# A change to a kernel

A Trainium2 kernel in raw Bass. Each change is traced through the code before it is run; then its result is given, and at the end why.

## The inputs

From the reference program:

~~~python
kernel_name = 'mk_conv_preact_d1_conv_nchw64_r2_faa51e'
_drawn_inputs = setup_inputs
def setup_inputs(seed: int=0):
    np.random.seed(seed)
    _w = jnp.asarray
    def _rec_inputs():
        import jax
        import jax.numpy as jnp
        _gk = jax.random.key(seed)
        x = 7.22e-05 + 1 * jax.random.normal(jax.random.fold_in(_gk, 1), (32, 32, 32, 32), jnp.float32)
        return x
    x = _rec_inputs()
    def _L0_conv_setup():
        import jax, jax.numpy as jnp
        import numpy as np
        PS = 8
        E = 8
        def patchify(x, ps):
            B, C, h, w = x.shape
            nv, nh = (h // ps, w // ps)
            xp = jnp.pad(x, ((0, 0), (0, 0), (1, 1), (1, 1)))
            k = ps + 2
            iv = jnp.arange(nv)[:, None] * ps + jnp.arange(k)[None, :]
            ih = jnp.arange(nh)[:, None] * ps + jnp.arange(k)[None, :]
            win = xp[:, :, iv[:, None, :, None], ih[None, :, None, :]]
            return win.reshape(B * nv * nh, C, k, k)
        def unpatchify(y, h, w, ps):
            y = y[:, :, 1:-1, 1:-1]
            nv, nh = (h // ps, w // ps)
            C = y.shape[1]
            p = y.reshape(-1, C, nv * nh, ps * ps)
            B = p.shape[0]
            p = p.transpose(0, 1, 3, 2)
            p = p.reshape(B, C, ps, ps, nv, nh)
            p = p.transpose(0, 1, 4, 2, 5, 3)
            return p.reshape(B, C, h, w)
        key = jax.random.key(seed)
        k1, k2, k3 = jax.random.split(key, 3)
        C = 32
        x = jax.random.normal(k1, (32, C, 32, 32), dtype=jnp.float32)
        Wg = jax.random.normal(k2, (C, E), dtype=jnp.float32) * 0.05
        bg = jnp.zeros((E,), dtype=jnp.float32)
        Wexp = jax.random.normal(k3, (E, C, C, 3, 3), dtype=jnp.float32) * 0.05
        bexp = jnp.zeros((E, C), dtype=jnp.float32)
        return {'x': x, 'Wg': Wg, 'bg': bg, 'Wexp': Wexp, 'bexp': bexp}
    _L0_conv_all = _L0_conv_setup()
    _L0_conv_in = {k: v for k, v in _L0_conv_all.items() if k in ('Wg', 'bg', 'Wexp', 'bexp')}
    del _L0_conv_all
    return {'x': x, 'L0_conv_Wg': _L0_conv_in['Wg'], 'L0_conv_bg': _L0_conv_in['bg'], 'L0_conv_Wexp': _L0_conv_in['Wexp'], 'L0_conv_bexp': _L0_conv_in['bexp']}
def setup_inputs(seed=0):
    import zlib
    import numpy as np
    out = dict(_drawn_inputs(seed))
    spreads = {'L0_conv_bg': (0.0, 0.1), 'L0_conv_bexp': (0.0, 0.8)}
    factors = {}
    for name, (base, spread) in spreads.items():
        noise = np.random.default_rng([zlib.crc32(name.encode()), seed]).standard_normal(out[name].shape)
        drawn = base * np.exp(spread * noise) if base else spread * noise
        out[name] = jnp.asarray(drawn.astype(out[name].dtype))
    for name, factor in factors.items():
        out[name] = (out[name] * factor).astype(out[name].dtype)
    return out
~~~

## The kernel

This version passes the check below.

~~~python
from contextlib import ExitStack
import concourse.bass as bass
from concourse import mybir
B, C, H, W = 32, 32, 32, 32
E, TAPS, PS = 8, 3, 8
NB = 5
NP = NB * NB
GI, GROUPS = 4, B // 4
GN = GI * NP
PIX = PS * PS
WIN = PS + 2
PITCH = NB * PS + 2
KROWS = PS * WIN
KC = TAPS * C + 1
NW = TAPS * C
WG = C // 16
PARTS = 3
LOT, LOTS = NB, NP // NB
CH = 5
CHUNKS = [(t, min(CH, NW - t)) for t in range(0, NW, CH)]
WARM_UP = 10
C_ID, C_OWN, C_PATCH, C_CODE, C_END = 0, 128, 256, 256 + NP, 384 + NP
ROUTING_AT = {0: "turn", 1: "logits", 6: "select"}
def group_order(has_next):
    chunks = [("chunk", c) for c in range(len(CHUNKS))] if has_next else []
    order = []
    for n in range(NP):
        order.append(("conv", n))
        if has_next and n in ROUTING_AT:
            order.append((ROUTING_AT[n],))
        if n > max(ROUTING_AT) and len(chunks) > 3:
            order.append(chunks.pop(0))
        if n >= LOT and n % LOT == 3:
            order.append(("blocks", n // LOT - 1))
    order.append(("blocks", LOTS - 1))
    order += chunks
    return order + [("channels", 0), ("channels", 1)]
def build(nc, x, wg, bg, wexp, bexp, consts, out):
    fp32, bf16 = mybir.dt.float32, mybir.dt.bfloat16
    ALU, ACT, AX = mybir.AluOpType, mybir.ActivationFunctionType, mybir.AxisListType
    with ExitStack() as ctx:
        def sb(name, shape, dt=fp32):
            return ctx.enter_context(nc.sbuf_tensor(name, shape, dt))
        def bank(name, banks=1):
            return ctx.enter_context(nc.psum_tensor(name, [128, 512 * banks], fp32))
        def sem(name):
            return ctx.enter_context(nc.semaphore(name))
        XG = [sb(f"XG{u}", [128, GN, KROWS]) for u in range(2)]
        WS = [sb(f"WS{u}", [128, GN, NW]) for u in range(2)]
        XR = [sb(f"XR{u}", [128, GI, 256]) for u in range(2)]
        XN = sb("XN", [128, PITCH * PITCH])
        WIND = sb("WIND", [128, NP * WIN * WIN])
        Y = sb("Y", [PIX, GI, NP * C])
        Z = [sb(f"Z{i}", [128, LOT, PIX]) for i in range(2)]
        KEPT = sb("KEPT", [64, GI, 4, C * 4])
        WP = sb("WP", [128, C, TAPS, KC], bf16)
        BT = sb("BT", [128, WG])
        CONST = sb("CONST", [128, C_END])
        IDB = sb("IDB", [128, 128], bf16)
        WGT = sb("WGT", [C, E])
        BG = sb("BG", [128, E])
        STATS = sb("STATS", [128, GROUPS, 12])
        MV = sb("MV", [128, GROUPS, 2])
        VAR, ROOT, RSTD, NEWT = (sb(n, [128, GROUPS]) for n in ("VAR", "ROOT", "RSTD", "NEWT"))
        SUMS = sb("SUMS", [128, NP])
        FEAT = [sb(f"FEAT{u}", [128, C]) for u in range(2)]
        FEATT = sb("FEATT", [C, GN])
        LOGIT, LMINUS, LEXP, LCODE = (sb(n, [128, E]) for n in ("LOGIT", "LMINUS", "LEXP", "LCODE"))
        LMAX, LSUM, LPICK, PROB = (sb(n, [128, 1]) for n in ("LMAX", "LSUM", "LPICK", "PROB"))
        HOT = sb("HOT", [128, 128], bf16)
        PSEL = sb("PSEL", [128, NP])
        HOTT = sb("HOTT", [128, GN], bf16)
        PB = [sb(f"PB{u}", [128, NP]) for u in range(2)]
        XALL = WS[1][:].rearrange("p n w -> p (n w)")[:, 0:GROUPS * H * W].rearrange("p (g f) -> p g f", g=GROUPS)
        XC = WIND[:, 0:H * W]
        ident = CONST[:, C_ID:C_ID + 128]
        WROW = WG * TAPS * KC
        spare = XG[1][:].rearrange("p n k -> p (n k)")
        WR = spare[:, 0:WG * C * 9]
        W0 = spare[:, 1024:1024 + WROW]
        WPART = spare[:, 2048:2048 + PARTS * WROW // 2].bitcast(bf16).rearrange("p (t f) -> p t f", t=PARTS)
        conv_bank = [bank(f"conv_bank{i}") for i in range(2)]
        chunk_bank = [bank(f"chunk_bank{i}") for i in range(2)]
        channels_bank = [bank(f"channels_bank{i}") for i in range(2)]
        blocks_bank = bank("blocks_bank", 2)
        parts_dram = nc.dram_tensor("weight_parts", (PARTS, 128, WROW), bf16).ap()
        windows_dram = [nc.dram_tensor(f"windows{u}", (GI * C * NP, WIN * WIN), fp32).ap() for u in range(2)]
        sums_dram = [nc.dram_tensor(f"sums{u}", (GI * C, NP), fp32).ap() for u in range(2)]
        x_loaded = [sem(f"x_loaded{g}") for g in range(GROUPS)]
        xc_loaded = sem("xc_loaded")
        w_loaded, bias_loaded, small_loaded = sem("w_loaded"), sem("bias_loaded"), sem("small_loaded")
        parts_split, parts_written, wp_loaded = sem("parts_split"), sem("parts_written"), sem("wp_loaded")
        pads_set = sem("pads_set")
        chain = sem("chain")
        var_ready, root_ready, normalised = sem("var_ready"), sem("root_ready"), sem("normalised")
        windows_ready, windows_written = sem("windows_ready"), sem("windows_written")
        sums_ready, sums_written, feat_loaded = sem("sums_ready"), sem("sums_written"), sem("feat_loaded")
        xg_loaded = [sem(f"xg_loaded{u}") for u in range(2)]
        residual_loaded = [sem(f"residual_loaded{u}") for u in range(2)]
        turned, feat_ready, logits_done = sem("turned"), sem("feat_ready"), sem("logits_done")
        centred, exp_done = sem("centred"), sem("exp_done")
        onehot_ready, select_done, select_copied = sem("onehot_ready"), sem("select_done"), sem("select_copied")
        chunk_done, chunk_copied = sem("chunk_done"), sem("chunk_copied")
        conv_done, z_ready = sem("conv_done"), sem("z_ready")
        blocks_done, blocks_copied = sem("blocks_done"), sem("blocks_copied")
        pool_go, pe_go, kept_ready = sem("pool_go"), sem("pe_go"), sem("kept_ready")
        channels_done, out_ready, out_stored = sem("channels_done"), sem("out_ready"), sem("out_stored")
        NCH = len(CHUNKS)
        x_rows = x.rearrange("(g b) c h w -> g (b c) (h w)", b=GI)
        x_rows_all = x.rearrange("b c h w -> (b c) (h w)")
        x_quarters = x.rearrange("b c (v r) w -> (c v) b (r w)", v=4)
        out_quarters = out.rearrange("b c (v r) w -> (c v) b (r w)", v=4)
        block = ctx.enter_context(nc.Block())
        @block.sync
        def _(sp):
            sp.dma_start(XALL[:, 0, :], x_rows[0]).then_inc(x_loaded[0], 16)
            sp.dma_start(WR, wexp.rearrange("e (g c) i h w -> (e g) (c i h w)", c=WG)).then_inc(w_loaded, 16)
            sp.dma_start(BT[:], bexp.rearrange("e (g c) -> (e g) c", c=WG)).then_inc(bias_loaded, 16)
            def write_windows(g, u):
                sp.wait_ge(windows_ready, g + 1)
                sp.dma_start(windows_dram[u].rearrange("(p k) w -> p (k w)", k=NP), WIND[:]
                             ).then_inc(windows_written, 16)
            def read_patches(u):
                for ky in range(TAPS):
                    sp.dma_start(XG[u][ky * C:(ky + 1) * C],
                                 windows_dram[u].rearrange("(n j) w -> j n w", j=C)[:, :, ky * WIN:ky * WIN + KROWS]
                                 ).then_inc(xg_loaded[u], 16)
            def quarters(g, u):
                sp.dma_start(XR[u][:], x_quarters[:, bass.ds(g * GI, GI), :]).then_inc(residual_loaded[u], 16)
            sp.wait_ge(pads_set, 3)
            write_windows(0, 0)
            sp.wait_ge(windows_written, 16)
            read_patches(0)
            for g in range(1, GROUPS):
                sp.dma_start(XALL[:, g, :], x_rows[g]).then_inc(x_loaded[g], 16)
            sp.wait_ge(parts_split, 1)
            sp.dma_start(parts_dram.rearrange("t p f -> p t f"), WPART).then_inc(parts_written, 16)
            sp.wait_ge(parts_written, 16)
            sp.wait_ge(pads_set, 4)
            sp.dma_start(WP[0:PARTS * E].rearrange("p c k m -> p (c k m)"),
                         parts_dram.rearrange("t (e g) f -> (t e) (g f)", g=16)).then_inc(wp_loaded, 16)
            quarters(0, 0)
            write_windows(1, 1)
            sp.wait_ge(pads_set, 5)
            def group(g, u, has_next, has_second, i):
                if has_next:
                    sp.wait_ge(windows_written, g * 16 + 32)
                if has_second:
                    sp.dma_start(XC, x_rows_all[bass.ds((g + 2) * GI * C, GI * C), :]).then_inc(xc_loaded, 16)
                if has_next:
                    read_patches(1 - u)
                    sp.wait_ge(out_stored, g * 32 + 16)
                    quarters(g + 1, 1 - u)
                if has_second:
                    write_windows(g + 2, u)
                for q in range(2):
                    sp.wait_ge(out_ready, g * 2 + q + 1)
                    sp.dma_start(out_quarters[:, bass.ds(g * GI + 2 * q, 2), :],
                                 XR[u][:, 2 * q:2 * q + 2, :]).then_inc(out_stored, 16)
            sp.sem_inc(out_stored, 16)
            with sp.Fori(0, 3) as i:
                for u in range(2):
                    group(i * 2 + u, u, True, True, i)
            group(6, 0, True, False, 3)
            group(7, 1, False, False, 3)
            sp.wait_ge(out_stored, 16 + 32 * GROUPS)
        @block.gpsimd
        def _(pool):
            pool.dma_start(CONST[:], consts).then_inc(small_loaded, 16)
            pool.dma_start(WGT[:], wg).then_inc(small_loaded, 16)
            pool.dma_start(BG[:], bass.AP(bg.tensor, 0, [[0, 128], [1, E]])).then_inc(small_loaded, 16)
            regions = [(XN[:], 0.0), (HOT[:], 0.0), (XG[0][TAPS * C:KC], 1.0), (WP[:], 0.0)]
            for n, (region, value) in enumerate(regions):
                nc.gpsimd.memset(region, value).then_inc(pads_set, 1)
                pool.wait_ge(pads_set, n + 1)
            def features(g, u):
                pool.wait_ge(sums_ready, g + 1)
                pool.sem_inc(pool_go, 1)
                pool.dma_start(sums_dram[u], SUMS[:]).then_inc(sums_written, 16)
                pool.wait_ge(sums_written, g * 16 + 16)
                pool.sem_inc(pool_go, 1)
                pool.dma_start(FEAT[u][0:GN], sums_dram[u].rearrange("p k -> (p k)").rearrange("(n j) -> n j", j=C)
                               ).then_inc(feat_loaded, 16)
            def crop(g):
                done = 0
                for lot in range(LOTS):
                    pool.wait_ge(blocks_copied, g * LOTS + lot + 1)
                    pool.sem_inc(pool_go, 1)
                    whole = (lot + 1) * LOT * C // NP
                    for b in range(GI):
                        kept = nc.gpsimd.tensor_copy(
                            bass.AP(KEPT, b * 16 * C + done * 4, [[GI * 16 * C, PIX], [4 * C, 4], [1, 4 * (whole - done)]]
                                    ).rearrange("p h (c v) -> p h c v", v=4),
                            bass.AP(Y, b * NP * C + done * NP,
                                    [[GI * NP * C, PIX], [1, 4], [NP, whole - done], [NB, 4]]))
                        if lot == LOTS - 1:
                            kept.then_inc(kept_ready, 1)
                    done = whole
            features(0, 0)
            features(1, 1)
            pool.wait_ge(parts_written, 16)
            nc.gpsimd.memset(XG[1][TAPS * C:KC], 1.0).then_inc(pads_set, 1)
            with pool.Fori(0, (GROUPS - 2) // 2) as i:
                for u in range(2):
                    pool.wait_ge(feat_loaded, (i * 2 + u) * 16 + 32)
                    pool.sem_inc(pool_go, 1)
                    features(i * 2 + u + 2, u)
                    crop(i * 2 + u)
            crop(GROUPS - 2)
            crop(GROUPS - 1)
        @block.vector
        def _(dve):
            steps = [0]
            def then_next(ins):
                steps[0] += 1
                ins.then_inc(chain, 1)
                dve.wait_ge(chain, steps[0])
            def restart_chain():
                dve.sem_clear(chain)
                steps[0] = 0
            def statistics(first, end, turn):
                for g in range(first, end):
                    dve.wait_ge(x_loaded[g], 16)
                    for h in range(2):
                        last = nc.vector.bn_stats(STATS[:, g, 6 * h:6 * h + 6], XALL[:, g, 512 * h:512 * (h + 1)])
                then_next(last)
                for g in range(first, end):
                    last = nc.vector.bn_aggr(MV[:, g, :], STATS[:, g, :])
                then_next(last)
                r, t, v = (a[:, first:end] for a in (RSTD, NEWT, VAR))
                nc.vector.tensor_scalar(v, MV[:, first:end, 1], 1e-5, None, ALU.add).then_inc(var_ready, 1)
                dve.wait_ge(root_ready, turn)
                then_next(nc.vector.reciprocal(r, ROOT[:, first:end]))
                then_next(nc.vector.tensor_tensor(t, r, r, ALU.mult))
                then_next(nc.vector.tensor_tensor(t, t, v, ALU.mult))
                then_next(nc.vector.tensor_scalar(t, t, -0.5, 1.5, ALU.mult, ALU.add))
                then_next(nc.vector.tensor_tensor(r, r, t, ALU.mult))
            def normalise(g, rows):
                inside = bass.AP(XN, PITCH + 1, [[PITCH * PITCH, 128], [PITCH, H], [1, W]])
                nc.vector.tensor_scalar(inside, rows.rearrange("p (h w) -> p h w", w=W),
                                        MV[:, bass.ds(g, 1), 0], RSTD[:, bass.ds(g, 1)],
                                        ALU.subtract, ALU.mult).then_inc(normalised, 1)
                dve.wait_ge(normalised, g + 1)
            def windows(g, first, end):
                size = NB * WIN * WIN
                for vi in range(first, end):
                    last = nc.vector.tensor_copy(
                        WIND[:, vi * size:(vi + 1) * size].rearrange("p (h r s) -> p h r s", h=NB, r=WIN),
                        bass.AP(XN, vi * PS * PITCH, [[PITCH * PITCH, 128], [PS, NB], [PITCH, WIN], [1, WIN]]))
                if end == NB:
                    last.then_inc(windows_ready, 1)
            def sums(g):
                dve.wait_ge(windows_ready, g + 1)
                if not isinstance(g, int) or g:
                    dve.wait_ge(sums_written, g * 16)
                nc.vector.tensor_reduce(SUMS[:], WIND[:].rearrange("p (k w) -> p k w", k=NP),
                                        AX.X, ALU.add).then_inc(sums_ready, 1)
            def split_weights():
                then_next(nc.vector.memset(W0, 0.0))
                dve.wait_ge(w_loaded, 16)
                raw = WR.rearrange("p (c i k x) -> p c k i x", c=WG, i=C, k=TAPS)
                w0 = W0.rearrange("p (c x m) -> p c x m", c=WG, x=TAPS)
                for kx in range(TAPS):
                    nc.vector.tensor_copy(w0[:, :, kx, 0:TAPS * C].rearrange("p c (k i) -> p c k i", k=TAPS),
                                          raw[:, :, :, :, kx])
                dve.wait_ge(bias_loaded, 16)
                then_next(nc.vector.tensor_copy(w0[:, :, 0, TAPS * C], BT[:]))
                then_next(nc.vector.tensor_copy(WPART[:, 0, :], W0))
                then_next(nc.vector.tensor_tensor(W0, W0, WPART[:, 0, :], ALU.subtract))
                then_next(nc.vector.tensor_copy(WPART[:, 1, :], W0))
                then_next(nc.vector.tensor_tensor(W0, W0, WPART[:, 1, :], ALU.subtract))
                nc.vector.tensor_copy(WPART[:, 2, :], W0).then_inc(parts_split, 1)
            def turn(g):
                dve.wait_ge(turned, g + 1)
                nc.vector.tensor_copy(FEATT[:], chunk_bank[0][0:C, 0:GN]).then_inc(feat_ready, 1)
            def routing(g):
                dve.wait_ge(logits_done, g + 1)
                then_next(nc.vector.scalar_tensor_tensor(LOGIT[0:GN], chunk_bank[0][0:GN, 128:128 + E],
                                                         1.0 / (WIN * WIN), BG[0:GN], ALU.mult, ALU.add))
                then_next(nc.vector.tensor_reduce(LMAX[0:GN], LOGIT[0:GN], AX.X, ALU.max))
                nc.vector.tensor_scalar(LMINUS[0:GN], LOGIT[0:GN], LMAX[0:GN], None,
                                        ALU.subtract).then_inc(centred, 1)
                dve.wait_ge(centred, g + 1)
                then_next(nc.vector.scalar_tensor_tensor(LCODE[0:GN], LMINUS[0:GN], 0.0,
                                                         CONST[0:GN, C_CODE:C_CODE + E], ALU.is_ge, ALU.mult))
                then_next(nc.vector.tensor_reduce(LPICK[0:GN], LCODE[0:GN], AX.X, ALU.min))
                nc.vector.tensor_scalar(HOT[0:GN], CONST[0:GN, C_CODE:C_CODE + 128], LPICK[0:GN], None, ALU.is_equal)
                dve.wait_ge(exp_done, g + 1)
                then_next(nc.vector.reciprocal(PROB[0:GN], LSUM[0:GN]))
                nc.vector.tensor_scalar(PSEL[0:GN], CONST[0:GN, C_PATCH:C_PATCH + NP], PROB[0:GN], None,
                                        ALU.mult).then_inc(onehot_ready, 1)
            def selection(g, u):
                dve.wait_ge(select_done, g + 1)
                nc.vector.tensor_copy(HOTT[:], chunk_bank[1][:, 0:GN])
                nc.vector.tensor_copy(PB[u][:], chunk_bank[1][:, 128:128 + NP]).then_inc(select_copied, 1)
            def weigh(g, u, lot):
                dve.wait_ge(conv_done, g * LOTS + lot + 1)
                prob = bass.AP(PB[u], lot * LOT, [[NP, 128], [1, LOT], [0, PIX]])
                nc.vector.scalar_tensor_tensor(Z[lot % 2][:],
                                               conv_bank[lot % 2][:, 0:LOT * PIX].rearrange("p (n s) -> p n s", s=PIX),
                                               0.0, prob, ALU.max, ALU.mult).then_inc(z_ready, 1)
            def residual(g, u, q, i):
                dve.wait_ge(residual_loaded[u], 16 * (i + 1))
                dve.wait_ge(channels_done, g * 2 + q + 1)
                cells = XR[u][:, 2 * q:2 * q + 2, :].rearrange("p b (r h s) -> p (b r) h s", h=4, s=PS)
                blocks = channels_bank[q][:].rearrange("p (h r s) -> p r h s", h=4, s=PS)
                nc.vector.tensor_tensor(cells, blocks, cells, ALU.add).then_inc(out_ready, 1)
            statistics(0, 1, 1)
            dve.wait_ge(pads_set, 2)
            normalise(0, XALL[:, 0, :])
            windows(0, 0, NB)
            sums(0)
            split_weights()
            dve.wait_ge(small_loaded, 16 * 3)
            nc.vector.tensor_copy(IDB[:], ident)
            turn(0)
            routing(0)
            selection(0, 0)
            statistics(1, GROUPS, 2)
            dve.wait_ge(windows_written, 16)
            normalise(1, XALL[:, 1, :])
            windows(1, 0, NB)
            sums(1)
            restart_chain()
            def group(g, u, has_next, has_second, i):
                if has_next:
                    turn(g + 1)
                    routing(g + 1)
                weigh(g, u, 0)
                if has_next:
                    selection(g + 1, 1 - u)
                if has_second:
                    dve.wait_ge(xc_loaded, g * 16 + 16)
                    normalise(g + 2, XC)
                weigh(g, u, 1)
                if has_second:
                    windows(g + 2, 0, NB)
                weigh(g, u, 2)
                if has_second:
                    sums(g + 2)
                for lot in range(3, LOTS):
                    weigh(g, u, lot)
                for q in range(2):
                    residual(g, u, q, i)
                restart_chain()
            with dve.Fori(0, 3) as i:
                for u in range(2):
                    group(i * 2 + u, u, True, True, i)
            group(6, 0, True, False, 3)
            group(7, 1, False, False, 3)
        @block.scalar
        def _(act):
            act.wait_ge(var_ready, 1)
            nc.scalar.activation(ROOT[:, 0:1], VAR[:, 0:1], ACT.Sqrt).then_inc(root_ready, 1)
            def exponent(g):
                act.wait_ge(centred, g + 1)
                nc.scalar.activation(LEXP[0:GN], LMINUS[0:GN], ACT.Exp, accum_out=LSUM[0:GN]).then_inc(exp_done, 1)
            def chunk(g, u, c):
                t, n = CHUNKS[c]
                act.wait_ge(chunk_done, g * NCH + c + 1)
                nc.scalar.copy(bass.AP(WS[u], t, [[GN * NW, KC], [1, n], [NW, GN]]),
                               chunk_bank[c % 2][0:KC, 0:n * GN].rearrange("p (t n) -> p t n", n=GN)
                               ).then_inc(chunk_copied, 1)
            def blocks(g, lot):
                act.wait_ge(blocks_done, g * LOTS + lot + 1)
                nc.scalar.copy(Y[:, :, lot * LOT * C:(lot + 1) * LOT * C].rearrange("p b (n c) -> p n b c", c=C),
                               blocks_bank[0:PIX, 0:LOT * 128].rearrange("p (n b c) -> p n b c", n=LOT, b=GI)
                               ).then_inc(blocks_copied, 1)
            exponent(0)
            for c in range(NCH):
                chunk(0, 0, c)
            act.wait_ge(var_ready, 2)
            nc.scalar.activation(ROOT[:, 1:], VAR[:, 1:], ACT.Sqrt).then_inc(root_ready, 1)
            def group(g, u, has_next):
                for step in group_order(has_next):
                    if step[0] == "select":
                        exponent(g + 1)
                    elif step[0] == "chunk":
                        chunk(g + 1, 1 - u, step[1])
                    elif step[0] == "blocks":
                        blocks(g, step[1])
            with act.Fori(0, 3) as i:
                for u in range(2):
                    group(i * 2 + u, u, True)
            group(6, 0, True)
            group(7, 1, False)
        @block.tensor
        def _(pe):
            def turn(g, u):
                pe.wait_ge(feat_loaded, g * 16 + 16)
                nc.tensor.transpose(chunk_bank[0][0:C, 0:GN], FEAT[u][0:GN, :], CONST[0:GN, C_ID:C_ID + GN]
                                    ).then_inc(turned, 1)
            def logits(g):
                pe.wait_ge(feat_ready, g + 1)
                nc.tensor.matmul(chunk_bank[0][0:GN, 128:128 + E], FEATT[:], WGT[:],
                                 start=True, stop=True).then_inc(logits_done, 1)
            def select(g):
                pe.wait_ge(onehot_ready, g + 1)
                nc.tensor.matmul(chunk_bank[1][:, 0:GN], HOT[0:GN, :], IDB[0:GN, 0:GN], start=True, stop=True)
                nc.tensor.matmul(chunk_bank[1][:, 128:128 + NP], CONST[0:GN, C_OWN:C_OWN + 128],
                                 PSEL[0:GN], start=True, stop=True).then_inc(select_done, 1)
            def chunk(g, c):
                t, n = CHUNKS[c]
                if c < 2:
                    pe.wait_ge(select_copied, g + 1)
                else:
                    pe.wait_ge(chunk_copied, g * NCH + c - 1)
                for j in range(n):
                    kx, co = divmod(t + j, C)
                    last = nc.tensor.matmul(chunk_bank[c % 2][0:KC, j * GN:(j + 1) * GN],
                                            WP[:, co, kx, :], HOTT[:], start=True, stop=True)
                last.then_inc(chunk_done, 1)
            def conv(u, n):
                for kx in range(TAPS):
                    for b in range(GI):
                        patch = b * NP + n
                        o = conv_bank[n // LOT % 2][b * C:(b + 1) * C, n % LOT * PIX:(n % LOT + 1) * PIX]
                        taps = bass.AP(XG[u], patch * KROWS + kx, [[GN * KROWS, KC], [WIN, PS], [1, PS]])
                        last = nc.tensor.matmul(o, WS[u][0:KC, patch, kx * C:(kx + 1) * C], taps,
                                                start=kx == 0, stop=kx == TAPS - 1)
                return last
            def blocks(g, lot):
                pe.wait_ge(z_ready, g * LOTS + lot + 1)
                if lot:
                    pe.wait_ge(blocks_copied, g * LOTS + lot)
                pe.sem_inc(pe_go, 1)
                for j in range(LOT):
                    last = nc.tensor.transpose(blocks_bank[0:PIX, j * 128:(j + 1) * 128], Z[lot % 2][:, j, :], ident)
                last.then_inc(blocks_done, 1)
            def channels(g, q):
                for b in range(2):
                    pe.wait_ge(kept_ready, g * GI + 2 * q + b + 1)
                    pe.sem_inc(pe_go, 1)
                    for hi in range(4):
                        at = (hi * 2 + b) * PIX
                        last = nc.tensor.transpose(channels_bank[q][:, at:at + PIX], KEPT[:, 2 * q + b, hi],
                                                   CONST[0:PIX, C_ID:C_ID + PIX])
                last.then_inc(channels_done, 1)
            pe.wait_ge(small_loaded, 16 * 3)
            turn(0, 0)
            logits(0)
            select(0)
            pe.wait_ge(wp_loaded, 16)
            for c in range(NCH):
                chunk(0, c)
            pe.wait_ge(xg_loaded[0], 16 * TAPS)
            dense = WP[:].rearrange("p c k m -> p (c k m)")[:, 0:512]
            for _ in range(WARM_UP):
                nc.tensor.matmul(channels_bank[0][:], IDB[:], dense, start=True, stop=True)
            def group(g, u, has_next, i):
                pe.wait_ge(chunk_copied, (g + 1) * NCH)
                pe.wait_ge(xg_loaded[u], 16 * TAPS * (i + 1))
                for step in group_order(has_next):
                    if step[0] == "conv":
                        last = conv(u, step[1])
                        if step[1] % LOT == LOT - 1:
                            last.then_inc(conv_done, 1)
                    elif step[0] == "turn":
                        turn(g + 1, 1 - u)
                    elif step[0] == "logits":
                        logits(g + 1)
                    elif step[0] == "select":
                        select(g + 1)
                    elif step[0] == "chunk":
                        chunk(g + 1, step[1])
                    elif step[0] == "blocks":
                        blocks(g, step[1])
                    else:
                        channels(g, step[1])
            with pe.Fori(0, 3) as i:
                for u in range(2):
                    group(i * 2 + u, u, True, i)
            group(6, 0, True, 3)
            group(7, 1, False, 3)
def constants():
    import numpy as np
    c = np.zeros((128, C_END), np.float32)
    c[:, C_ID:C_ID + 128] = np.eye(128)
    for b in range(GI):
        for n in range(NP):
            c[b * NP + n, C_OWN + b * C:C_OWN + (b + 1) * C] = 1.0
            c[b * NP + n, C_PATCH + n] = 1.0
    c[:, C_CODE:C_CODE + 128] = 1.0
    for part in range(PARTS):
        c[:, C_CODE + part * E:C_CODE + (part + 1) * E] = np.arange(E) - E
    return c
def kernel(x, L0_conv_Wg, L0_conv_bg, L0_conv_Wexp, L0_conv_bexp):
    import numpy as np
    import concourse.bacc as bacc
    from concourse.bass_utils import run_bass_kernel_spmd
    nc = bacc.Bacc("TRN2", target_bir_lowering=False, num_devices=1)
    given = {"x": x, "wg": L0_conv_Wg, "bg": L0_conv_bg, "wexp": L0_conv_Wexp, "bexp": L0_conv_bexp}
    arrays = {name: np.ascontiguousarray(a) for name, a in given.items()}
    arrays["consts"] = constants()
    args = [nc.dram_tensor(name, a.shape, mybir.dt.from_np(a.dtype), kind="ExternalInput").ap()
            for name, a in arrays.items()]
    out = nc.dram_tensor("out", (B, C, H, W), mybir.dt.float32, kind="ExternalOutput").ap()
    build(nc, *args, out)
    result = run_bass_kernel_spmd(nc, [arrays], core_ids=[0])
    return result.results[0]["out"]
~~~

## The check

Each version is built for the chip and then run in the instruction-level simulator with its race detector on. The run must end, and the outputs must be finite and agree with the reference within bounds. A version can fail by a data race, a semaphore race, a deadlock, NaN or inf, wrong values, a read of memory that it has not written, or a refusal by the build. The simulator fills memory that was never written with NaN and refuses most reads of bytes that still belong to an earlier tile. The race detector takes semaphore waits and drains, with what follows from them, as order. Queue order serves between TensorE's matmuls and transposes, except in the row-tile case below; on another engine it does not order a compute instruction's write after an earlier compute instruction's read, whatever the distance. It also counts as data races, when nothing orders them, two engines on one PSUM bank and 32-partition quadrant, reads included; two matmuls from different row tiles of one tiling mode into one bank and quadrant; and two Pool instructions in which different Q7 cores both read or both write the same 16 partitions, the cores being counted from each operand's start partition. A wait on an engine's compute instruction covers its earlier compute instructions. Most reads of SBUF or PSUM bytes last written under another tensor's name are refused, padding included.

## Change 1, to the kernel above

~~~diff
--- before.py
+++ after.py
@@ -20,7 +20,7 @@
 CHUNKS = [(t, min(CH, NW - t)) for t in range(0, NW, CH)]
 WARM_UP = 10
 C_ID, C_OWN, C_PATCH, C_CODE, C_END = 0, 128, 256, 256 + NP, 384 + NP
-ROUTING_AT = {0: "turn", 1: "logits", 6: "select"}
+ROUTING_AT = {4: "turn", 5: "logits", 9: "select"}
 def group_order(has_next):
     chunks = [("chunk", c) for c in range(len(CHUNKS))] if has_next else []
     order = []
@@ -30,6 +30,8 @@
             order.append((ROUTING_AT[n],))
         if n > max(ROUTING_AT) and len(chunks) > 3:
             order.append(chunks.pop(0))
+            if n % 5 == 4:
+                order.append(chunks.pop(0))
         if n >= LOT and n % LOT == 3:
             order.append(("blocks", n // LOT - 1))
     order.append(("blocks", LOTS - 1))
@@ -83,6 +85,7 @@
         chunk_bank = [bank(f"chunk_bank{i}") for i in range(2)]
         channels_bank = [bank(f"channels_bank{i}") for i in range(2)]
         blocks_bank = bank("blocks_bank", 2)
+        FIRST_BANKS = chunk_bank + conv_bank
         parts_dram = nc.dram_tensor("weight_parts", (PARTS, 128, WROW), bf16).ap()
         windows_dram = [nc.dram_tensor(f"windows{u}", (GI * C * NP, WIN * WIN), fp32).ap() for u in range(2)]
         sums_dram = [nc.dram_tensor(f"sums{u}", (GI * C, NP), fp32).ap() for u in range(2)]
@@ -90,11 +93,12 @@
         xc_loaded = sem("xc_loaded")
         w_loaded, bias_loaded, small_loaded = sem("w_loaded"), sem("bias_loaded"), sem("small_loaded")
         parts_split, parts_written, wp_loaded = sem("parts_split"), sem("parts_written"), sem("wp_loaded")
-        pads_set = sem("pads_set")
+        pads_set, ones_set, pool_chain = sem("pads_set"), sem("ones_set"), sem("pool_chain")
         chain = sem("chain")
         var_ready, root_ready, normalised = sem("var_ready"), sem("root_ready"), sem("normalised")
         windows_ready, windows_written = sem("windows_ready"), sem("windows_written")
         sums_ready, sums_written, feat_loaded = sem("sums_ready"), sem("sums_written"), sem("feat_loaded")
+        first_sums_written, first_feat_loaded = sem("first_sums_written"), sem("first_feat_loaded")
         xg_loaded = [sem(f"xg_loaded{u}") for u in range(2)]
         residual_loaded = [sem(f"residual_loaded{u}") for u in range(2)]
         turned, feat_ready, logits_done = sem("turned"), sem("feat_ready"), sem("logits_done")
@@ -116,6 +120,8 @@
             sp.dma_start(XALL[:, 0, :], x_rows[0]).then_inc(x_loaded[0], 16)
             sp.dma_start(WR, wexp.rearrange("e (g c) i h w -> (e g) (c i h w)", c=WG)).then_inc(w_loaded, 16)
             sp.dma_start(BT[:], bexp.rearrange("e (g c) -> (e g) c", c=WG)).then_inc(bias_loaded, 16)
+            for g in range(1, 5):
+                sp.dma_start(XALL[:, g, :], x_rows[g]).then_inc(x_loaded[g], 16)
             def write_windows(g, u):
                 sp.wait_ge(windows_ready, g + 1)
                 sp.dma_start(windows_dram[u].rearrange("(p k) w -> p (k w)", k=NP), WIND[:]
@@ -127,25 +133,18 @@
                                  ).then_inc(xg_loaded[u], 16)
             def quarters(g, u):
                 sp.dma_start(XR[u][:], x_quarters[:, bass.ds(g * GI, GI), :]).then_inc(residual_loaded[u], 16)
-            sp.wait_ge(pads_set, 3)
             write_windows(0, 0)
             sp.wait_ge(windows_written, 16)
             read_patches(0)
-            for g in range(1, GROUPS):
+            for g in range(5, GROUPS):
                 sp.dma_start(XALL[:, g, :], x_rows[g]).then_inc(x_loaded[g], 16)
-            sp.wait_ge(parts_split, 1)
-            sp.dma_start(parts_dram.rearrange("t p f -> p t f"), WPART).then_inc(parts_written, 16)
-            sp.wait_ge(parts_written, 16)
-            sp.wait_ge(pads_set, 4)
-            sp.dma_start(WP[0:PARTS * E].rearrange("p c k m -> p (c k m)"),
-                         parts_dram.rearrange("t (e g) f -> (t e) (g f)", g=16)).then_inc(wp_loaded, 16)
             quarters(0, 0)
             write_windows(1, 1)
-            sp.wait_ge(pads_set, 5)
             def group(g, u, has_next, has_second, i):
                 if has_next:
                     sp.wait_ge(windows_written, g * 16 + 32)
                 if has_second:
+                    sp.wait_ge(sums_ready, g + 2)
                     sp.dma_start(XC, x_rows_all[bass.ds((g + 2) * GI * C, GI * C), :]).then_inc(xc_loaded, 16)
                 if has_next:
                     read_patches(1 - u)
@@ -166,18 +165,31 @@
             sp.wait_ge(out_stored, 16 + 32 * GROUPS)
         @block.gpsimd
         def _(pool):
-            pool.dma_start(CONST[:], consts).then_inc(small_loaded, 16)
-            pool.dma_start(WGT[:], wg).then_inc(small_loaded, 16)
-            pool.dma_start(BG[:], bass.AP(bg.tensor, 0, [[0, 128], [1, E]])).then_inc(small_loaded, 16)
-            regions = [(XN[:], 0.0), (HOT[:], 0.0), (XG[0][TAPS * C:KC], 1.0), (WP[:], 0.0)]
-            for n, (region, value) in enumerate(regions):
-                nc.gpsimd.memset(region, value).then_inc(pads_set, 1)
-                pool.wait_ge(pads_set, n + 1)
+            steps = [0]
+            def then_next(ins):
+                steps[0] += 1
+                ins.then_inc(pool_chain, 1)
+                pool.wait_ge(pool_chain, steps[0])
+            def split_weights():
+                pool.wait_ge(pads_set, 1)
+                pool.wait_ge(w_loaded, 16)
+                raw = WR.rearrange("p (c i k x) -> p c k i x", c=WG, i=C, k=TAPS)
+                w0 = W0.rearrange("p (c x m) -> p c x m", c=WG, x=TAPS)
+                for kx in range(TAPS):
+                    nc.gpsimd.tensor_copy(w0[:, :, kx, 0:TAPS * C].rearrange("p c (k i) -> p c k i", k=TAPS),
+                                          raw[:, :, :, :, kx])
+                pool.wait_ge(bias_loaded, 16)
+                then_next(nc.gpsimd.tensor_copy(w0[:, :, 0, TAPS * C], BT[:]))
+                then_next(nc.gpsimd.tensor_copy(WPART[:, 0, :], W0))
+                then_next(nc.gpsimd.tensor_tensor(W0, W0, WPART[:, 0, :], ALU.subtract))
+                then_next(nc.gpsimd.tensor_copy(WPART[:, 1, :], W0))
+                then_next(nc.gpsimd.tensor_tensor(W0, W0, WPART[:, 1, :], ALU.subtract))
+                nc.gpsimd.tensor_copy(WPART[:, 2, :], W0).then_inc(parts_split, 1)
             def features(g, u):
                 pool.wait_ge(sums_ready, g + 1)
                 pool.sem_inc(pool_go, 1)
                 pool.dma_start(sums_dram[u], SUMS[:]).then_inc(sums_written, 16)
-                pool.wait_ge(sums_written, g * 16 + 16)
+                pool.wait_ge(sums_written, g * 16)
                 pool.sem_inc(pool_go, 1)
                 pool.dma_start(FEAT[u][0:GN], sums_dram[u].rearrange("p k -> (p k)").rearrange("(n j) -> n j", j=C)
                                ).then_inc(feat_loaded, 16)
@@ -196,13 +208,15 @@
                         if lot == LOTS - 1:
                             kept.then_inc(kept_ready, 1)
                     done = whole
-            features(0, 0)
+            split_weights()
+            pool.wait_ge(parts_split, 1)
+            nc.gpsimd.memset(XG[0][TAPS * C:KC], 1.0).then_inc(ones_set, 1)
             features(1, 1)
             pool.wait_ge(parts_written, 16)
-            nc.gpsimd.memset(XG[1][TAPS * C:KC], 1.0).then_inc(pads_set, 1)
+            nc.gpsimd.memset(XG[1][TAPS * C:KC], 1.0).then_inc(ones_set, 1)
             with pool.Fori(0, (GROUPS - 2) // 2) as i:
                 for u in range(2):
-                    pool.wait_ge(feat_loaded, (i * 2 + u) * 16 + 32)
+                    pool.wait_ge(feat_loaded, (i * 2 + u) * 16 + 16)
                     pool.sem_inc(pool_go, 1)
                     features(i * 2 + u + 2, u)
                     crop(i * 2 + u)
@@ -251,25 +265,12 @@
                     last.then_inc(windows_ready, 1)
             def sums(g):
                 dve.wait_ge(windows_ready, g + 1)
-                if not isinstance(g, int) or g:
-                    dve.wait_ge(sums_written, g * 16)
+                if isinstance(g, int) and g == 1:
+                    dve.wait_ge(first_sums_written, 16)
+                elif not isinstance(g, int):
+                    dve.wait_ge(sums_written, (g - 1) * 16)
                 nc.vector.tensor_reduce(SUMS[:], WIND[:].rearrange("p (k w) -> p k w", k=NP),
                                         AX.X, ALU.add).then_inc(sums_ready, 1)
-            def split_weights():
-                then_next(nc.vector.memset(W0, 0.0))
-                dve.wait_ge(w_loaded, 16)
-                raw = WR.rearrange("p (c i k x) -> p c k i x", c=WG, i=C, k=TAPS)
-                w0 = W0.rearrange("p (c x m) -> p c x m", c=WG, x=TAPS)
-                for kx in range(TAPS):
-                    nc.vector.tensor_copy(w0[:, :, kx, 0:TAPS * C].rearrange("p c (k i) -> p c k i", k=TAPS),
-                                          raw[:, :, :, :, kx])
-                dve.wait_ge(bias_loaded, 16)
-                then_next(nc.vector.tensor_copy(w0[:, :, 0, TAPS * C], BT[:]))
-                then_next(nc.vector.tensor_copy(WPART[:, 0, :], W0))
-                then_next(nc.vector.tensor_tensor(W0, W0, WPART[:, 0, :], ALU.subtract))
-                then_next(nc.vector.tensor_copy(WPART[:, 1, :], W0))
-                then_next(nc.vector.tensor_tensor(W0, W0, WPART[:, 1, :], ALU.subtract))
-                nc.vector.tensor_copy(WPART[:, 2, :], W0).then_inc(parts_split, 1)
             def turn(g):
                 dve.wait_ge(turned, g + 1)
                 nc.vector.tensor_copy(FEATT[:], chunk_bank[0][0:C, 0:GN]).then_inc(feat_ready, 1)
@@ -305,22 +306,24 @@
                 cells = XR[u][:, 2 * q:2 * q + 2, :].rearrange("p b (r h s) -> p (b r) h s", h=4, s=PS)
                 blocks = channels_bank[q][:].rearrange("p (h r s) -> p r h s", h=4, s=PS)
                 nc.vector.tensor_tensor(cells, blocks, cells, ALU.add).then_inc(out_ready, 1)
+            for n, region in enumerate((W0, XN[:], HOT[:], WP[:])):
+                nc.vector.memset(region, 0.0).then_inc(pads_set, 1)
             statistics(0, 1, 1)
-            dve.wait_ge(pads_set, 2)
+            dve.wait_ge(pads_set, 4)
             normalise(0, XALL[:, 0, :])
             windows(0, 0, NB)
             sums(0)
-            split_weights()
             dve.wait_ge(small_loaded, 16 * 3)
             nc.vector.tensor_copy(IDB[:], ident)
+            statistics(1, 2, 2)
             turn(0)
             routing(0)
             selection(0, 0)
-            statistics(1, GROUPS, 2)
             dve.wait_ge(windows_written, 16)
             normalise(1, XALL[:, 1, :])
             windows(1, 0, NB)
             sums(1)
+            statistics(2, GROUPS, 3)
             restart_chain()
             def group(g, u, has_next, has_second, i):
                 if has_next:
@@ -350,27 +353,43 @@
             group(7, 1, False, False, 3)
         @block.scalar
         def _(act):
-            act.wait_ge(var_ready, 1)
-            nc.scalar.activation(ROOT[:, 0:1], VAR[:, 0:1], ACT.Sqrt).then_inc(root_ready, 1)
+            def root(first, end, turn):
+                act.wait_ge(var_ready, turn)
+                nc.scalar.activation(ROOT[:, first:end], VAR[:, first:end], ACT.Sqrt).then_inc(root_ready, 1)
             def exponent(g):
                 act.wait_ge(centred, g + 1)
                 nc.scalar.activation(LEXP[0:GN], LMINUS[0:GN], ACT.Exp, accum_out=LSUM[0:GN]).then_inc(exp_done, 1)
-            def chunk(g, u, c):
+            def chunk(g, u, c, banks=chunk_bank):
                 t, n = CHUNKS[c]
                 act.wait_ge(chunk_done, g * NCH + c + 1)
                 nc.scalar.copy(bass.AP(WS[u], t, [[GN * NW, KC], [1, n], [NW, GN]]),
-                               chunk_bank[c % 2][0:KC, 0:n * GN].rearrange("p (t n) -> p t n", n=GN)
+                               banks[c % len(banks)][0:KC, 0:n * GN].rearrange("p (t n) -> p t n", n=GN)
                                ).then_inc(chunk_copied, 1)
             def blocks(g, lot):
                 act.wait_ge(blocks_done, g * LOTS + lot + 1)
                 nc.scalar.copy(Y[:, :, lot * LOT * C:(lot + 1) * LOT * C].rearrange("p b (n c) -> p n b c", c=C),
                                blocks_bank[0:PIX, 0:LOT * 128].rearrange("p (n b c) -> p n b c", n=LOT, b=GI)
                                ).then_inc(blocks_copied, 1)
+            act.dma_start(CONST[:], consts).then_inc(small_loaded, 16)
+            act.dma_start(WGT[:], wg).then_inc(small_loaded, 16)
+            act.dma_start(BG[:], bass.AP(bg.tensor, 0, [[0, 128], [1, E]])).then_inc(small_loaded, 16)
+            root(0, 1, 1)
+            act.wait_ge(parts_split, 1)
+            act.dma_start(parts_dram.rearrange("t p f -> p t f"), WPART).then_inc(parts_written, 16)
+            act.wait_ge(parts_written, 16)
+            act.wait_ge(pads_set, 4)
+            act.dma_start(WP[0:PARTS * E].rearrange("p c k m -> p (c k m)"),
+                          parts_dram.rearrange("t (e g) f -> (t e) (g f)", g=16)).then_inc(wp_loaded, 16)
+            act.wait_ge(sums_ready, 1)
+            act.dma_start(sums_dram[0], SUMS[:]).then_inc(first_sums_written, 16)
+            act.wait_ge(first_sums_written, 16)
+            act.dma_start(FEAT[0][0:GN], sums_dram[0].rearrange("p k -> (p k)").rearrange("(n j) -> n j", j=C)
+                          ).then_inc(first_feat_loaded, 16)
+            root(1, 2, 2)
             exponent(0)
             for c in range(NCH):
-                chunk(0, 0, c)
-            act.wait_ge(var_ready, 2)
-            nc.scalar.activation(ROOT[:, 1:], VAR[:, 1:], ACT.Sqrt).then_inc(root_ready, 1)
+                chunk(0, 0, c, FIRST_BANKS)
+            root(2, GROUPS, 3)
             def group(g, u, has_next):
                 for step in group_order(has_next):
                     if step[0] == "select":
@@ -387,7 +406,6 @@
         @block.tensor
         def _(pe):
             def turn(g, u):
-                pe.wait_ge(feat_loaded, g * 16 + 16)
                 nc.tensor.transpose(chunk_bank[0][0:C, 0:GN], FEAT[u][0:GN, :], CONST[0:GN, C_ID:C_ID + GN]
                                     ).then_inc(turned, 1)
             def logits(g):
@@ -399,15 +417,15 @@
                 nc.tensor.matmul(chunk_bank[1][:, 0:GN], HOT[0:GN, :], IDB[0:GN, 0:GN], start=True, stop=True)
                 nc.tensor.matmul(chunk_bank[1][:, 128:128 + NP], CONST[0:GN, C_OWN:C_OWN + 128],
                                  PSEL[0:GN], start=True, stop=True).then_inc(select_done, 1)
-            def chunk(g, c):
+            def chunk(g, c, banks=chunk_bank):
                 t, n = CHUNKS[c]
-                if c < 2:
+                if c < len(banks):
                     pe.wait_ge(select_copied, g + 1)
                 else:
-                    pe.wait_ge(chunk_copied, g * NCH + c - 1)
+                    pe.wait_ge(chunk_copied, g * NCH + c + 1 - len(banks))
                 for j in range(n):
                     kx, co = divmod(t + j, C)
-                    last = nc.tensor.matmul(chunk_bank[c % 2][0:KC, j * GN:(j + 1) * GN],
+                    last = nc.tensor.matmul(banks[c % len(banks)][0:KC, j * GN:(j + 1) * GN],
                                             WP[:, co, kx, :], HOTT[:], start=True, stop=True)
                 last.then_inc(chunk_done, 1)
             def conv(u, n):
@@ -437,13 +455,15 @@
                                                    CONST[0:PIX, C_ID:C_ID + PIX])
                 last.then_inc(channels_done, 1)
             pe.wait_ge(small_loaded, 16 * 3)
+            pe.wait_ge(first_feat_loaded, 16)
             turn(0, 0)
             logits(0)
             select(0)
             pe.wait_ge(wp_loaded, 16)
             for c in range(NCH):
-                chunk(0, c)
+                chunk(0, c, FIRST_BANKS)
             pe.wait_ge(xg_loaded[0], 16 * TAPS)
+            pe.wait_ge(ones_set, 2)
             dense = WP[:].rearrange("p c k m -> p (c k m)")[:, 0:512]
             for _ in range(WARM_UP):
                 nc.tensor.matmul(channels_bank[0][:], IDB[:], dense, start=True, stop=True)
@@ -456,6 +476,7 @@
                         if step[1] % LOT == LOT - 1:
                             last.then_inc(conv_done, 1)
                     elif step[0] == "turn":
+                        pe.wait_ge(feat_loaded, g * 16 + 16)
                         turn(g + 1, 1 - u)
                     elif step[0] == "logits":
                         logits(g + 1)
~~~

### Trace

1. Hunks in order.
- `ROUTING_AT` moves turn, logits and select from 0, 1, 6 to 4, 5, 9; `group_order` gains a second pop at `n % 5 == 4`.
- `FIRST_BANKS` joins chunk_bank and conv_bank.
- New semaphores are `ones_set`, `pool_chain`, `first_sums_written` and `first_feat_loaded`.
- SP loads x groups 1 to 4 earlier, drops the pad waits, gives away the weight DMAs and waits `sums_ready` before the XC load.
- Pool takes `split_weights`; its memsets move or go to `ones_set`; `features(0, 0)` goes; `sums_written` and `feat_loaded` thresholds drop by 16.
- DVE loses `split_weights`, gains four memsets on `pads_set`, and splits statistics in three.
- ACT gains the constant, weight and first-feature DMAs, `root`, and chunks over four banks.
- PE gets four-bank first chunks, moved `feat_loaded` waits and an `ones_set` wait.

2. `group_order` by hand. NW = 96 and CH = 5 give NCH = 20 chunks. At n = 4 comes conv 4, then turn. At n = 5: conv 5, logits. At n = 8: conv 8, then `("blocks", 0)`, since 8 >= 5 and 8 % 5 == 3. At n = 9: conv 9, select. Chunks start at n = 10. Pops through n = 13 total 4, through 14 total 6, through 18 total 10, through 19 total 12, through 23 total 16. At n = 24, four remain, so both pops happen and two remain for the tail. The list is never popped empty. PE and ACT use the same list, so chunk order agrees.

3. Does the new place of select disturb anything keyed to it? ACT runs `exponent(g + 1)` at the `select` step. Formerly this was n = 6, ahead of `("blocks", 0)` at n = 8. Now ACT runs `blocks(g, 0)` first and `exponent(g + 1)` after it. This relation needs the DVE order, taken up in step 7.

4. Prologue weights. DVE memsets W0 first and raises `pads_set` to 1; Pool waits for 1, then `w_loaded` and `bias_loaded`. WR covers floats 0 to 575, W0 1024 to 1605 (WROW = 582), WPART 2048 to 2920, so they are disjoint. Pool's arithmetic is on SBUF operands, starts at partition 0 and is chained through `then_next`; the first such wait also covers the three kx copies. The Pool operands avoid PSUM, as the Trainium skill requires. ACT waits `parts_split`, writes the parts, waits `parts_written` and `pads_set` 4, then fills WP. No cycle arises here.

Does SP's `read_patches(1)` overwrite WPART before ACT's DMA has read it, now that SP has no `parts_written` wait? SP waits `windows_written` 32, hence `windows_ready` 2, hence DVE past `routing(0)`, whose `exp_done` comes from ACT after `act.wait_ge(parts_written, 16)`. That chain closes the question. The ones rows lie at partition 96, outside the patch writes, and PE waits `ones_set` 2, which needs both memsets.

5. Prologue features. ACT waits `sums_ready` 1, stores SUMS, waits, then loads FEAT[0]; PE waits `first_feat_loaded`. DVE `sums(1)` waits `first_sums_written`. Pool's group 1 raises `sums_written` to 16, and its wait for `g * 16` is 16. In loop trip g = 0, Pool waits `feat_loaded` 16 and DVE's sums(2) waits 16; at g = 5, sums(7) waits 96, which is groups 1 to 6. PE's turn(1) waits 16 and turn(7) waits 112. The counts agree. FEAT[0] is rewritten only after sums(2), which follows DVE's `turn(0)`.

6. First chunks over four banks. Chunk c >= 4 waits `chunk_copied` >= c - 3, which means chunk c - 4 is copied. Group 0's convs wait `chunk_copied` 20, so conv_bank is free. The roots: DVE statistics turns 1, 2, 3 meet ACT's root(0,1,1), root(1,2,2) and root(2,8,3). DVE asks for turn 2 after sums(0), which ACT's earlier `sums_ready` wait needs, so that ends. Turn 3 comes after sums(1), while ACT first finishes its 20 chunks, fed by selection(0). The prologue therefore completes.

7. Group 0 of the loop, with all engines. PE does conv 0 to 4 (`conv_done` 1), then turn(1), conv 5, and logits(1) after DVE raises `feat_ready`; then conv 6, 7, 8. Next is `blocks(0, 0)`, which starts with `pe.wait_ge(z_ready, g * LOTS + lot + 1)`, value 1.

DVE's group is unchanged: `turn(g + 1)`, `routing(g + 1)`, then `weigh(g, u, 0)`. The only producer of `z_ready` is weigh. In routing(1), DVE raises `centred` to 2, computes LCODE, LPICK and HOT, then stops at `dve.wait_ge(exp_done, g + 1)`, which is `exp_done` >= 2. The prologue has supplied only 1.

ACT's first relevant step is `blocks(0, 0)`, with `act.wait_ge(blocks_done, g * LOTS + lot + 1)`, value 1. `exponent(1)`, which would raise `exp_done` to 2, sits behind it.

The ring is PE waits for `z_ready` 1 from DVE; DVE waits for `exp_done` 2 from ACT; ACT waits for `blocks_done` 1 from PE.

8. Can any side break the ring? `blocks_done` is incremented only by the last transpose of PE's blocks, which lies after its wait. `exp_done` is incremented only by exponent. No second producer of `z_ready` exists. Each engine meets its own waits in program order, so a ready later instruction does not pass the wait. The ring forms on every schedule. In the old order, ACT's exponent came before its blocks step, and no ring formed.

9. Remaining places, briefly. The XC load waits `sums_ready` g + 2 as well as `windows_written`, so DVE's reduction of WIND is finished before SP overwrites it. The rewrite of conv_bank[0] at conv 10 lies behind `blocks(g, 0)` and its z_ready wait, so no PSUM conflict opens there. `restart_chain` comes after statistics(2, 8, 3) has met its waits, as the only waits on `chain` are DVE's own.

10. Weighing. The prologue shows no race in the traced chains, despite many moved waits. The certain fault is the three-engine ring in group 0, from moving select behind `("blocks", 0)` while DVE still routes before weighing lot 0. The forecast is a hang in the first loop trip, with SP and Pool left waiting behind it.

Verdict before the run: it deadlocks (chance of passing: 2 in 100).

### Result

The version deadlocked.

~~~text
DeadlockException: Deadlock detected!
simulate(): machine quiescent with 8 timeline(s) still parked — deadlock:
  Core 0: DVE waits for ACT, ACT waits for PE, PE waits for DVE.
  The program has branches, so an instruction said to be still to come may never run.
  Core 0: DVE is stuck at I-571 (Reciprocal, kernel.py:290): exp_done (Sem137) is 1 and must be >= 2. ACT I-865 (Activation, kernel.py:361) would add 1, but comes 2 instructions after I-861, where ACT is stuck; 2 more instructions would add to it.
  Core 0: ACT is stuck at I-861 (TensorCopy, kernel.py:370): blocks_done (Sem145) is 0 and must be >= 1. PE I-1422 (Matmult, kernel.py:446) would add 1, but comes 5 instructions after I-1417, where PE is stuck; 19 more instructions would add to it.
  Core 0: PE is stuck at I-1417 (EventSemaphore, just before kernel.py:446): z_ready (Sem144) is 0 and must be >= 1. DVE I-579 (TensorScalarPtr, kernel.py:300) would add 1, but comes 3 instructions after I-571, where DVE is stuck; 19 more instructions would add to it.
  Core 0: PL is stuck at I-249 (EventSemaphore, just before kernel.py:191): sums_ready (Sem124) is 2 and must be >= 3. DVE I-621 (TensorReduce, kernel.py:272) would add 1, but comes 20 instructions after I-571, where DVE is stuck; 1 more instruction would add to it.
  Core 0: SP is stuck at I-116 (DMACopy, kernel.py:127): windows_ready (Sem122) is 2 and must be >= 3. DVE I-610 (TensorCopy, kernel.py:261) would add 1, b
~~~

## Trying a fix

Steps 7 and 8 found this ring: DVE lacks `exp_done` 2, ACT `blocks_done` 1, PE `z_ready` 1. `weigh(g, u, 0)` needs nothing from `routing(g + 1)`, so putting it first frees PE and ACT while `ROUTING_AT` keeps 4, 5, 9.

~~~diff
--- before.py
+++ after.py
@@ -327,9 +327,8 @@
             restart_chain()
             def group(g, u, has_next, has_second, i):
+                weigh(g, u, 0)
                 if has_next:
                     turn(g + 1)
                     routing(g + 1)
-                weigh(g, u, 0)
-                if has_next:
                     selection(g + 1, 1 - u)
                 if has_second:
~~~

`weigh(g, u, 0)` waits only for `conv_done` after conv 4. Its `z_ready` lets PE run `blocks(g, 0)`, ACT copy it and then run `exponent(g + 1)`, so routing finishes before select at 9. Z[0] is rewritten after PE's conv 4, hence after the preceding group's transposes. The risk is a fault in the new prologue or chunk order that the hang hid; the traced waits show none. Chance of passing: 88 in 100.

The patched version passed the check.

The pass confirms that the patch cures the ring and that no fault which it hid fails the check; no hunk was tested alone, and the patched version was not run on a chip. It adds no wait and keeps `ROUTING_AT`. It gives up DVE's routing ahead of weighing lot 0, and ACT's exponent still follows its lot 0 blocks copy. Setting `9: "select"` to 8 is another place, untried.

## Why change 1 failed

The deciding rule comes from the code and the message: each engine meets its waits in program order, so an increment behind its own engine's blocked wait cannot release another engine. Before the change, "select" at n = 6 kept ACT's exponent ahead of blocks at n = 8. A chip would be harmed too (not run): the Trainium skill's page on debugging hangs lists an unsatisfiable set of semaphore waits as a cause of a hang.

The trace in hindsight. The forecast of a hang was right. Step 7 decided it, after step 3 had raised the doubt, and step 8 ruled out another producer. The recount of steps 2, 4 and 5 holds: 20 chunks, 4 popped by n = 13, 18 by n = 24 and two left; WR ends at float 575, W0 at 1605, WPART at 2920; `sums_written` 96 at DVE's last wait on it and `feat_loaded` 112 at PE's. That the prologue completes, as step 6 says, was already settled by DVE being stuck inside the loop's first group. The failing run left open the races past the hang, such as step 5's rewrite of FEAT[0] and step 9's rewrite of conv_bank[0] at conv 10. The patched version keeps those lines and passed with the race detector on.

To carry over. When a shared step list is retimed, check each action that another engine ties to a moved step: here, whether ACT's `exponent(g + 1)` still precedes its first blocks wait, as it must while DVE needs it before it can weigh lot 0.
